# A change to a kernel

A Trainium2 kernel in raw Bass for eight cores. Each change is traced through the code before it is run; then its result is given, and at the end why.

## The inputs

From the reference program:

~~~python
kernel_name = 'mk_vit_tower_d2_tok_img256_r4_ace20c'
~~~

The reference program's inputs, by name, type and shape, before any split over the cores:

~~~text
x: float32 [16, 64, 128, 64]
L0_tok_W: float32 [64, 1152]
L0_attn_w_qkv: float32 [64, 192]
L0_attn_b_qkv: float32 [192]
L0_attn_w_proj: float32 [64, 64]
L0_attn_b_proj: float32 [64]
L0_ffn_gate_w: float32 [64, 16]
L0_ffn_gate_b: float32 [16]
L0_ffn_w1: float32 [16, 64, 128]
L0_ffn_b1: float32 [16, 128]
L0_ffn_w2: float32 [16, 128, 64]
L0_ffn_b2: float32 [16, 64]
L0_ffn_gamma: float32 [64]
L0_ffn_beta: float32 [64]
L1_attn_w_qkv: float32 [192, 64]
L1_attn_w_proj: float32 [64, 64]
L1_attn_b_proj: float32 [64]
L1_ffn_W_fx: float32 [64, 512]
L1_ffn_b_fx: float32 [512]
L1_ffn_W_x: float32 [64, 512]
L1_ffn_b_x: float32 [512]
L1_ffn_W_slice: float32 [64, 64]
L1_ffn_b_slice: float32 [64]
L1_ffn_W_q: float32 [64, 64]
L1_ffn_W_k: float32 [64, 64]
L1_ffn_W_v: float32 [64, 64]
L1_ffn_W_out: float32 [512, 64]
L1_ffn_b_out: float32 [64]
L1_ffn_temperature: float32 [1, 8, 1, 1]
~~~

## The kernel

This version passes the check below. Parts that the changes do not touch are left out, as marked.

~~~python
from contextlib import ExitStack
import numpy as np
import concourse.bass as bass
from concourse import mybir
ALU = mybir.AluOpType
ACT = mybir.ActivationFunctionType
AX = mybir.AxisListType
F32 = mybir.dt.float32
BF16 = mybir.dt.bfloat16
BF = np.dtype("bfloat16")
EPS = 1e-5
CORES = 8
NB = 2
P = 128
C = 64
T = 1024
# ... lines 17 to 21 left out
class Misc:
    def __init__(self, bank):
        self.bank, self.free = bank, None
    def take(self, pe):
        if self.free is not None:
            pe.wait_ge(*self.free)
def wide(v):
    return v.unsqueeze(2).broadcast_to([P, v.shape[1], C])
def dve_centre(dve, x, xc, xsq, sums, squares, sem, at, stages=range(5)):
    for stage in stages:
        if stage:
            dve.wait_ge(sem, at + stage)
# ... lines 34 to 46 left out
class Norm:
    def __init__(self, nc, ctx):
        def sb(n, shape, dt=F32):
            return ctx.enter_context(nc.sbuf_tensor(f"norm_{n}", shape, dt))
        def sem(n):
            return ctx.enter_context(nc.semaphore(f"norm_{n}"))
# ... lines 53 to 55 left out
        self.rest = sb("rest", [P, NT, C])
# ... lines 57 to 86 left out
    def act_x1(self, act, n, k):
# ... lines 88 to 91 left out
        act.activation(self.x12[:, :, 0, :], xn, ACT.Copy).then_inc(self.x1_done, 1)
        act.activation(self.x13[:, :, 0, :], xn, ACT.Copy).then_inc(self.x1_done, 1)
    def pool_split(self, pool, n, k):
        xn = self.split_source(n, k)
        pool.wait_ge(self.x1_done, 2 * k + 2)
        pool.tensor_tensor(self.x12[:, :, 1, :], xn, self.x12[:, :, 0, :], ALU.subtract).then_inc(self.split_done, 1)
        pool.tensor_tensor(self.rest[:], xn, self.x12[:, :, 0, :], ALU.subtract).then_inc(self.split_done, 1)
# ... lines 99 to 110 left out
    def act_keep(self, act, n, k, misc, which):
        xt = (self.xt12, self.xt13)[which][n % 2]
# ... lines 113 to 115 left out
def split3(eng, src, parts, rest, sem, at):
    eng.tensor_copy(parts[0], src).then_inc(sem, 1)
    eng.wait_ge(sem, at + 1)
    eng.tensor_tensor(rest, src, parts[0], ALU.subtract).then_inc(sem, 1)
    eng.wait_ge(sem, at + 2)
    eng.tensor_copy(parts[1], rest).then_inc(sem, 1)
    eng.wait_ge(sem, at + 3)
    eng.tensor_tensor(rest, rest, parts[1], ALU.subtract).then_inc(sem, 1)
    eng.wait_ge(sem, at + 4)
    eng.tensor_copy(parts[2], rest).then_inc(sem, 1)
    eng.wait_ge(sem, at + 5)
# ... lines 127 to 130 left out
def embed_phase(nc, ctx, mem, banks, norm, H, io):
    xs, ab, w18, dft, mw, ii = mem["xs"], mem["ab"], mem["w18"], mem["dft"], mem["mw"], mem["ii"]
    fold = banks[:, 6, :].rearrange("p (o k) -> p o k", o=C)
    halves = banks[:, 0:2, :].rearrange("p h (n v) -> p h n v", n=8)
    idle = banks[:, 5, :]
    both = banks[:, 2:4, :].rearrange("p h (b a c) -> p h b a c", b=NB, a=4)
    def sem(n):
        return ctx.enter_context(nc.semaphore(f"tok_{n}"))
# ... lines 139 to 141 left out
    def sync(sp):
        def step(what, b, arg):
            if what == "load":
                if b == 0:
                    sp.dma_start(w18[:], io["w18"]).then_inc(s_const, 16)
                    sp.dma_start(dft[:], io["dft"]).then_inc(s_const, 16)
                    sp.dma_start(ii[:], io["ii"]).then_inc(s_const, 16)
                for nh, rows in enumerate((slice(0, 9), slice(9, 17))):
                    sp.dma_start(xs[b][:, rows], io["x"][b][:, rows]).then_inc(x_loaded[b][nh], 16)
        return step
    def tensor(pe):
        def keep_warm(n):
            zeros = norm.x12[:].rearrange("p t k c -> p (t k c)")
# ... lines 155 to 217 left out
class AttentionPlan:
    GH = 4
    QT = 4
    def __init__(self, heads, hd, causal, early, parts, lead, fetched, begin, free):
        self.heads, self.hd, self.causal = heads, hd, causal
# ... lines 223 to 226 left out
        self.at = [(k, kt) for k, (_, _, qh) in enumerate(self.units) for kt in range(4 * qh + 4 if causal else NT)]
# ... lines 228 to 232 left out
        self.before = [sum(len(m) for m in self.maxima[:k]) for k in range(len(self.units) + 1)]
        listed = [(k, m) for k in range(len(self.units)) for m in range(len(self.maxima[k]))]
        self.first = [listed[early * i // parts:early * (i + 1) // parts] for i in range(parts)]
        self.first_ends = {k: next(i for i in range(parts) if early * (i + 1) // parts >= end)
                           for k, end in enumerate(self.before[1:]) if end <= early}
# ... lines 238 to 243 left out
    def spread(self, todo, lead, fetched, begin):
# ... lines 245 to 250 left out
        for g in range(len(self.at)):
# ... lines 252 to 258 left out
            while n < len(todo) and owed >= load[n] / 2 and g >= needs[n]:
                owed -= load[n]
                here.append(todo[n])
                n += 1
            owed = min(owed, 0.0) if n < len(todo) and g < needs[n] else owed
            found.append(here)
        return found
    def width(self, g):
        k, kt = self.at[g]
# ... lines 268 to 270 left out
    def last(self, g):
        return g + 1 == len(self.at) or self.at[g + 1][0] != self.at[g][0]
# ... lines 273 to 276 left out
        return [k for k, last in self.found_by.items() if last == g]
def attention_phase(nc, ctx, mem, banks, misc, norm, H, name, plan, item, io, h_ready, earlier, banks_free):
    heads, hd, causal = plan.heads, plan.hd, plan.causal
    GH, R, PACK, QT, U, STEPS = plan.GH, plan.R, plan.PACK, plan.QT, plan.U, plan.STEPS
    units, maxima, width = plan.units, plan.maxima, plan.width
    SCALE = float(hd) ** -0.5
    PROBS = mem["probs"].shape[1] // GH
    SCORES = 3
    scores_t = banks[:, 0:SCORES, :]
# ... lines 286 to 291 stand in the diff
    xn, xt, qk32, rest, parts = mem["xn"], mem["xt"], mem["qk32"], mem["rest"], mem["parts"]
    yy, yt, ot, rden = mem["yy"], mem["yt"], mem["ot"], mem["rden"]
    mxp, mneg, mrest, mparts_all, mrows = mem["mxp"], mem["mneg"], mem["mrest"], mem["mparts"], mem["mrows"]
    mparts = mparts_all[:].rearrange("p (a k j q) -> p a k j q", a=PACK, k=3, j=GH // PACK)
    ident, identb, mask = mem["ident"], mem["identb"], mem["mask"]
    def sb(n, shape, dt=F32):
        return ctx.enter_context(nc.sbuf_tensor(f"{name}_{n}", shape, dt))
    def sem(n):
        return ctx.enter_context(nc.semaphore(f"{name}_{n}"))
    wqk = sb("wqk", [P, 2, P])
    wv = sb("wv", [P, P])
    wp = sb("wp", [P, P])
# ... lines 304 to 309 stand in the diff
    xt_ready, xt_kept = sem("xt_ready"), sem("xt_kept")
    qk_ready, qk_kept, v_ready, v_kept = sem("qk_ready"), sem("qk_kept"), sem("v_ready"), sem("v_kept")
    parted, stack_written = sem("parted"), [sem(f"stack_written{half}") for half in range(2)]
    keys_written = [sem(f"keys_written{half}") for half in range(2)] if item == 0 else []
    stack_read = [[sem(f"stack_read{i}_{half}") for half in range(2)] for i in range(NB)]
    max_ready, max_done, mpath = sem("max_ready"), sem("max_done"), sem("mpath")
    mrow_ready, mrow_kept, mrow_loaded = sem("mrow_ready"), sem("mrow_kept"), sem("mrow_loaded")
    st_ready, exp_done, pv_done, ot_kept = sem("st_ready"), sem("exp_done"), sem("pv_done"), sem("ot_kept")
    o_ready, den_done, y_done = sem("o_ready"), sem("den_done"), sem("y_done")
    yt_ready, yt_kept, proj_ready, h_done = sem("yt_ready"), sem("yt_kept"), sem("proj_ready"), sem("h_done")
    loads = [(wqk, "wqk"), (wv, "wv"), (wp, "wp"), (bqk, "bqk"), (bv, "bv"), (bp, "bp")]
    if item == 0:
        loads += [(ident, "ident"), (identb, "identb"), (mask, "mask")]
    NCONST = 16 * len(loads)
# ... lines 324 to 330 stand in the diff
            for a in range(PACK):
                q_rows = stack[b, half, 0].rearrange("r (t a) x -> a r t x", a=PACK)[a]
                k_rows = stack[b, half, 1].rearrange("r (t a) x -> a r t x", a=PACK)[a]
                sp.dma_start(qs[b][64 * a:64 * a + R, half], q_rows).then_inc(stack_read[b][half], 16)
                sp.dma_start(ks[b][64 * a:64 * a + R, half, 0:heads].rearrange("p (t a) x -> p t a x", a=PACK)[:, :, a],
                             k_rows).then_inc(stack_read[b][half], 16)
        def send_rows(k):
            b, h0, qh = units[k]
            sp.wait_ge(mrow_kept, k + 1)
            for a in range(PACK):
                r0, t0, n = 64 * a + 6 * hd, h0 // PACK, GH // PACK
                sp.dma_start(qs[b][r0:r0 + 3, qh, t0:t0 + n], mrows[3 * QT * n * a:3 * QT * n * (a + 1), :])\
                  .then_inc(mrow_loaded, 16)
        def step(what, b, arg):
# ... lines 345 to 350 stand in the diff
                                     io["mfill"][side].rearrange("r h (f x) -> f (r h) x", f=2)).then_inc(s_fill, 16)
            elif what == "stack":
                for side in range(1 if POOL_STORES and b == 0 else 2):
                    store(sp, b, arg, side, stack_written[arg])
            elif what == "fetch":
                fetch(b, arg)
            elif what == "rows":
                send_rows(arg)
            elif what == "do":
                for k in plan.ended(b * STEPS + arg - 2):
                    send_rows(k)
            elif what == "end":
                sp.wait_ge(mrow_loaded, 16 * PACK * U * NB)
        return step
    POOL_STORES = item == 0
    def store(eng, b, half, side, written):
        src = parts[64 * side:64 * side + 64, :, 512 * half:512 * half + 512]
        rows = stack[b, half, side, 0:6 * hd].rearrange("(g d) h t -> (d h) g t", d=hd)
        eng.wait_ge(parted, 8 * b + 4 * half + 4)
        if side == 0:
            groups = (src[:, 0:1].broadcast_to([64, 3, 512]), src[:, 1:2].broadcast_to([64, 2, 512]), src[:, 2:3])
        else:
            groups = (src[:, 0:3], src[:, 0:2], src[:, 0:1])
# ... lines 374 to 382 stand in the diff
        eng.tensor_tensor(parts[:, 1, s], qk32[:, s], parts[:, 0, s], ALU.subtract).then_inc(parted, 1)
        eng.tensor_tensor(rest[:, s], qk32[:, s], parts[:, 0, s], ALU.subtract).then_inc(parted, 1)
        eng.wait_ge(parted, at + 2)
        eng.tensor_tensor(parts[:, 2, s], rest[:, s], parts[:, 1, s], ALU.subtract).then_inc(parted, 2)
    def gpsimd(pool):
        def step(what, b, arg):
            if what == "ln" and 4 in arg[1]:
                norm.pool_ln(pool, item + b, arg[0])
            elif what == "stack" and POOL_STORES and b == 0:
                store(pool, b, arg, 1, keys_written[arg])
            elif what == "parts" and arg[1] == "pool":
                split_qk(pool, b, arg[0])
            elif what == "consts":
                if PACK == 2:
                    for i in range(2):
                        pool.memset(qs[i][:].bitcast(F32), 0.0).then_inc(s_zero, 1)
                        pool.memset(ks[i][:].bitcast(F32), 0.0).then_inc(s_zero, 1)
        return step
    def scalar(act_e):
        def maxima_rows(k):
            act_e.wait_ge(mrow_ready, k + 1)
            if k:
                act_e.wait_ge(mrow_loaded, 16 * PACK * k)
            act_e.activation(mrows[:], short[:].bitcast(BF16)[0:GH * 3 * QT, 0:P], ACT.Copy).then_inc(mrow_kept, 1)
        def keep_out(g):
            k = plan.at[g][0]
            act_e.wait_ge(pv_done, g + 1)
            if k:
                act_e.wait_ge(o_ready, k)
            act_e.activation(ot[:], out_t, ACT.Copy).then_inc(ot_kept, 1)
        def exponentials(g):
            w, slot = width(g)[1], g % PROBS
            if g >= PROBS:
                act_e.wait_ge(pv_done, g + 1 - PROBS)
            for j in range(GH):
                n = GH * g + j
                act_e.wait_ge(st_ready, n + 1)
                act_e.activation(probs[:, GH * slot + j, 0:w], scores_t[:, n % SCORES, 0:w], ACT.Exp,
                                 scale=SCALE).then_inc(exp_done, 1)
        def step(what, b, arg):
            if what == "xt":
                act_e.wait_ge(xt_ready, 2 * b + arg + 1)
                src = way(b, arg).bank[:, 0:2 * P].rearrange("p (a c) -> p a c", a=2)
                act_e.activation(xt[:, 2 * arg:2 * arg + 2], src, ACT.Copy).then_inc(xt_kept, 1)
            elif what == "qk":
                if b:
                    act_e.wait_ge(parted, 8 * b - 4 + 4 * arg)
                    wait_stored(act_e, b - 1, arg)
                if b == 0:
                    act_e.wait_ge(s_const, NCONST)
                act_e.wait_ge(qk_ready, 2 * b + arg + 1)
                src = way(b, arg).bank[:].rearrange("p (e a c) -> p a e c", e=2, a=2)
                half = slice(512 * arg, 512 * arg + 512)
                dst = qk32[:, half].rearrange("p (a e c) -> p a e c", a=2, e=2)
# ... lines 437 to 442 stand in the diff
                g = b * STEPS + arg
                exponentials(g)
                for k in plan.ended(g - 2):
                    maxima_rows(k)
                if g and plan.last(g - 1):
                    keep_out(g - 1)
            elif what == "finish":
                keep_out(NB * STEPS - 1)
            elif what == "yt":
                act_e.wait_ge(yt_ready, b + 1)
                act_e.activation(yt[:], short[:].rearrange("p (a c) -> p a c", a=4), ACT.Copy).then_inc(yt_kept, 1)
        return step
    def tensor(pe):
        K = P if PACK == 2 else R
        fetched = []
        def maximum(k, m):
            b, h0, qh = units[k]
            qt, kh, j, w = maxima[k][m]
            n = plan.before[k] + m
            out, before = banks[:, plan.bank[n], :], plan.bank_before[n]
            if before is not None:
                pe.wait_ge(max_done, before + 1)
# ... lines 465 to 471 stand in the diff
                          ks[b][0:K, kh, hh, 0:w], start=True, stop=not diag)
            if diag:
                r = pe.matmul(out[:, w - P:w], identb[:], mask[:, 0, :], start=False, stop=True)
            r.then_inc(max_ready, 1)
        def maxima_rows(k):
            pe.wait_ge(mpath, 5 * k + 5)
            misc.take(pe)
            pe.transpose(short[:].bitcast(BF16)[0:GH * 3 * QT, 0:P], mparts_all[:], identb[:]).then_inc(mrow_ready, 1)
            misc.free = (mrow_kept, k + 1)
        def products(g):
            k, kt = plan.at[g]
            b, h0, qh = units[k]
            q0, w, _ = width(g)
            pe.wait_ge(exp_done, GH * g + GH)
            if g == 0:
                pe.wait_ge(max_done, plan.early)
# ... lines 488 to 490 left out
            for j in range(GH):
                r = pe.matmul(out_t[32 * j:32 * j + 32, q0 - 512 * qh:512], vv[b][:, kt, h0 + j, :],
                              probs[:, GH * slot + j, 0:w], start=(kt == 0), stop=plan.last(g),
                              skip_group_check=True)
            r.then_inc(pv_done, 1)
        def score(g, j):
            k, kt = plan.at[g]
            b, h0, qh = units[k]
# ... lines 499 to 503 left out
            r = pe.matmul(into, ks[b][0:K, kt // 4, h0 + j, P * (kt % 4):P * (kt % 4) + P],
                          qs[b][0:K, qh, (h0 + j) // PACK, q0 - 512 * qh:512], start=True, stop=not diag)
# ... lines 506 to 508 left out
        def find(g, part):
            for granule in plan.granules(g, part, 4):
                maximum(*granule)
        def step(what, b, arg):
            if what == "xt":
                if b == 0:
                    pe.wait_ge(s_const, NCONST)
                pe.wait_ge(norm.xn_done, 2 * (item + b) + arg + 1)
                way(b, arg).take(pe)
                for a in range(2):
                    t = 4 * arg + 2 * a
                    r = pe.transpose(way(b, arg).bank[:, P * a:P * a + P],
                                     xn[:, t:t + 2, :].rearrange("p a c -> p (a c)"), ident[:])
                r.then_inc(xt_ready, 1)
                way(b, arg).free = (xt_kept, 2 * b + arg + 1)
            elif what == "qk":
                way(b, arg).take(pe)
                for e in range(2):
                    r = pe.matmul(way(b, arg).bank[:, 256 * e:256 * e + 256], wqk[:, e, :],
# ... lines 528 to 533 stand in the diff
                    r = pe.matmul(short[:, P * a:P * a + P], xt[:, a, :], wv[:], start=True, stop=True)
                r.then_inc(v_ready, 1)
                misc.free = (v_kept, b + 1)
            elif what == "max0":
                if arg == 0:
                    opening[1].take(pe)
                    if earlier is not None:
                        pe.wait_ge(*earlier)
                for granule in plan.first[arg]:
                    maximum(*granule)
            elif what == "rows":
                maxima_rows(arg)
            elif what == "do":
                g = b * STEPS + arg
                k, kt = plan.at[g]
# ... lines 549 to 554 left out
                for j in range(GH - 1):
# ... lines 556 to 558 left out
                for ended in plan.ended(g - 2):
# ... lines 560 to 589 left out
    def vector(dve):
        def maximum(k, m):
# ... lines 592 to 594 left out
            dve.tensor_reduce(mxp[:, k % 4, j, qt % QT, kh:kh + 1], banks[:, plan.bank[n], 0:w], AX.X, ALU.max)\
               .then_inc(max_done, 1)
        def maxima_parts(k, stage):
# ... lines 598 to 600 left out
            if stage == 0:
                dve.wait_ge(max_done, plan.before[k + 1])
                halves = 1 if causal and units[k][2] == 0 else 2
# ... lines 604 to 615 left out
        def step(what, b, arg):
            h = H[:, b]
            if what == "consts":
                if earlier is None:
                    for i in range(2):
                        dve.memset(vv[i][:, :, 0:heads], 0.0).then_inc(v_set, 1)
# ... lines 622 to 624 left out
                for i in range(2):
                    dve.memset(vv[i][:, :, 0:heads, hd:hd + 1], 1.0).then_inc(v_set, 1)
                dve.wait_ge(v_set, 4 if earlier is None else 2)
            elif what == "ln":
# ... lines 629 to 631 left out
                norm.dve_ln(dve, item + b, half, stages, h[:, 4 * half:4 * half + 4])
            elif what == "scale":
                if b:
                    dve.wait_ge(xt_ready, 2 * b)
                elif earlier is not None:
                    dve.wait_ge(*earlier)
                norm.dve_scale(dve, item + b, arg, xn[:, 4 * arg:4 * arg + 4])
            elif what == "bias":
                if b == 0:
                    dve.wait_ge(s_const, NCONST)
# ... lines 642 to 648 stand in the diff
                        vv[b][:, t:t + 4, 0:heads, 0:hd],
                        short[:, C * t:C * t + 4 * C].rearrange("p (t h d) -> p t h d", t=4, h=heads),
                        bv[:].rearrange("p (h d) -> p h d", h=heads).unsqueeze(1).broadcast_to([P, 4, heads, hd]),
                        ALU.add)
                r.then_inc(v_kept, 1)
            elif what == "max0":
                for granule in plan.first[arg]:
                    maximum(*granule)
            elif what == "rows":
                for stage in range(5):
                    maxima_parts(arg, stage)
            elif what == "do":
                g = b * STEPS + arg
                here, ended = plan.granules(g, 0, 1), plan.ended(g - 1)
# ... lines 663 to 668 left out
            elif what == "sec":
                k = b * U + arg
                _, h0, qh = units[k]
                dve.wait_ge(o_ready, k + 1)
                src = short[:].rearrange("p (t j x) -> p t j x", t=4, j=GH)
                dve.reciprocal(rden[:], src[:, :, :, hd]).then_inc(den_done, 1)
                dve.wait_ge(den_done, k + 1)
                y = yy[b][:, 4 * qh:4 * qh + 4, h0 * hd:(h0 + 4) * hd]
                dve.tensor_tensor(y.rearrange("p t (j d) -> p t j d", j=GH), src[:, :, :, 0:hd],
                                  rden[:].unsqueeze(3).broadcast_to([P, 4, GH, hd]), ALU.mult).then_inc(y_done, 1)
            elif what == "proj":
                dve.wait_ge(proj_ready, b + 1)
                dve.wait_ge(bias_added, b + 1)
                dve.tensor_tensor(h, h, short[:].rearrange("p (t c) -> p t c", t=NT), ALU.add).then_inc(h_done, 1)
# ... lines 683 to 686 left out
def moe_phase(nc, ctx, mem, banks, misc, norm, H, item, io, h_ready, banks_free):
# ... lines 688 to 700 left out
    def sem(n):
        return ctx.enter_context(nc.semaphore(f"moe_{n}"))
# ... lines 703 to 715 left out
    def sync(sp):
        def step(what, b, arg):
            if what == "loads":
                sp.wait_ge(*mem["free"])
                for dst, key in small:
                    sp.dma_start(dst[:], io[key]).then_inc(s_const, 16)
                sp.dma_start(w1f[:], io["w1"]).then_inc(s_w1, 16)
                sp.dma_start(w2[:], io["w2"]).then_inc(s_w2, 16)
                sp.dma_start(sel[:], io["sel"]).then_inc(s_w2, 16)
        return step
    def gpsimd(pool):
        def add_pair(b, p):
            if p % 8:
# ... lines 729 to 732 left out
                pool.tensor_tensor(yt[:, half, :], yt[:, half, :], yw[:, p % 2, :], ALU.add).then_inc(pair_added, 1)
# ... lines 734 to 756 left out
    def scalar(a):
        def step(what, b, arg):
# ... lines 759 to 765 left out
            elif what == "gt":
                a.wait_ge(gt_ready, b + 1)
                a.activation(gt[b][:], short[:].bitcast(BF16)[:, 0:512].rearrange("p (t q) -> p t q", t=4),
                             ACT.Copy).then_inc(gt_kept, 1)
            elif what == "do":
# ... lines 771 to 778 left out
                if s % 2:
# ... lines 780 to 783 left out
                    a.activation(ws[:, p % 2, :], wb, ACT.Copy).then_inc(w_kept, 1)
# ... lines 785 to 858 left out
    def vector(dve):
# ... lines 860 to 864 left out
        def largest(b, at, src, k):
            revs = rev[:].unsqueeze(1).broadcast_to([P, NT, E])
            top_wait(b, at, dve.tensor_reduce(top[:, k, :], src[:], AX.X, ALU.max))
            top_wait(b, at + 1, dve.tensor_tensor(tmp[:], src[:], e16(top[:, k, :]), ALU.is_equal))
            top_wait(b, at + 2, dve.tensor_tensor(tmp[:], tmp[:], revs, ALU.mult))
            top_wait(b, at + 3, dve.tensor_reduce(top[:, 2 + k, :], tmp[:], AX.X, ALU.max))
            top_wait(b, at + 4, dve.tensor_tensor(hit[k][:], revs, e16(top[:, 2 + k, :]), ALU.is_equal))
# ... lines 872 to 883 left out
        def step(what, b, arg):
# ... lines 885 to 906 left out
            elif what == "top1":
                largest(b, 7, logit2, 1)
                top_wait(b, 12, dve.tensor_tensor(top[:, 4, :], top[:, 1, :], top[:, 0, :], ALU.subtract))
            elif what == "top2":
                dve.wait_ge(exp_ready, b + 1)
                top_wait(b, 13, dve.tensor_scalar(top[:, 6, :], top[:, 5, :], 1.0, None, ALU.add))
# ... lines 913 to 916 left out
                top_wait(b, 18, dve.tensor_tensor(gate[:], hit[0][:], hit[1][:], ALU.add))
# ... lines 918 to 931 left out
            elif what in ("joined0", "joined1"):
# ... lines 933 to 937 left out
                dve.tensor_tensor(y[:, s], mo, norm.xn[b][:, s, 0:C], ALU.add).then_inc(y_done, 1)
# ... lines 939 to 942 left out
            elif what == "yscale":
# ... lines 944 to 954 left out
                dve.tensor_tensor(H[:, b, s], H[:, b, s], y[:, s], ALU.add).then_inc(h_done, 1)
# ... lines 956 to 966 left out
def slice_phase(nc, ctx, mem, banks, misc, norm, H, item, io, out, h_ready, mem_free, xn_free, maxima_done,
# ... lines 968 to 975 left out
    wxt, wx0, wsl, temp, wfx, pick, wq, wk, wvt, wo, bo, wxs, wxr, wsp, wvo = (
        mem[n] for n in "wxt wx0 wsl temp wfx pick wq wk wvt wo bo wxs wxr wsp wvo".split())
    (mx, ls, es, rs, wn, wt, xw, rn, st, qt, wqk, vo, sa, sx, at, zz, ot, res) = (
        mem[n] for n in "mx ls es rs wn wt xw rn st qt wqk vo sa sx at zz ot res".split())
    ident, identb = mem["ident"], mem["identb"]
    def sem(n):
        return ctx.enter_context(nc.semaphore(f"sl_{n}"))
# ... lines 983 to 1003 left out
    def sync(sp):
        def step(what, b, arg):
            if what == "loads":
                sp.wait_ge(*mem_free)
                for dst, key in loads:
                    sp.dma_start(dst[:], io[key]).then_inc(s_const, 16)
            elif what == "add_h":
                for half in range(2):
                    sp.wait_ge(h_added, 2 * b + half + 1)
# ... lines 1013 to 1015 left out
            elif what == "finish":
                sp.wait_ge(out_written, 32 * NB)
        return step
    def gpsimd(pool):
# ... lines 1020 to 1025 left out
        def step(what, b, arg):
            if what == "loads":
                pool.wait_ge(*mem_free)
                for k, rows in enumerate((xw[:], vo[:])):
                    pool.memset(rows, 0.0).then_inc(zeroed, 1)
# ... lines 1031 to 1036 left out
            elif what == "fold_x":
                pool.wait_ge(s_const, NCONST)
                others = wxt[0:C].rearrange("p h (s c) -> p (h s) c", s=2)[:, :, 0:C - 1]
                pool.tensor_tensor(others, others, wx0[:].unsqueeze(2).broadcast_to([C, 2 * NH, C - 1]),
                                   ALU.subtract).then_inc(less_first, 1)
# ... lines 1042 to 1065 left out
    def scalar(a):
# ... lines 1067 to 1071 left out
        def step(what, b, arg):
# ... lines 1073 to 1078 left out
            elif what == "sums":
                a.wait_ge(zeroed, 5)
                a.wait_ge(xw_ready, b + 1)
                a.activation(xw[0:C + 1], xwp[0:C + 1, :], ACT.Copy).then_inc(xw_kept, 1)
            elif what == "qk":
                a.wait_ge(pe_result, NPE * b + 2)
                a.activation(flat(qt[:]), mb[:, 0:HG // 2], ACT.Copy).then_inc(act_result, 2)
# ... lines 1086 to 1094 left out
            elif what == "turn_p":
                a.wait_ge(pe_result, NPE * b + 5)
                a.activation(flat(at[:]), ma[:, 0:256], ACT.Copy).then_inc(act_result, 2)
            elif what == "spread_out":
                for half, side in enumerate(sides):
                    a.wait_ge(spread_ready, 2 * b + half + 1)
                    a.activation(ot[side], otp[side, :], ACT.Copy).then_inc(ot_kept, 1)
# ... lines 1102 to 1117 left out
    def tensor(pe):
# ... lines 1119 to 1139 left out
        def step(what, b, arg):
# ... lines 1141 to 1183 left out
            elif what == "v_out":
                if b:
                    pe.wait_ge(ot_kept, 2 * b)
                for h in range(NH):
                    side = sides[h % 2]
# ... lines 1189 to 1191 left out
            elif what == "scores":
                pe.wait_ge(act_result, NACT * b + 2)
                for h in range(NH):
                    side = sides[h % 2]
# ... lines 1196 to 1251 left out
    def vector(dve):
        def sums(n):
            dve.wait_ge(es_ready, n + 1)
            dve.tensor_reduce(rs[:, n % 2, 0, :], by_head(es[:, n % 2, :]), AX.X, ALU.add).then_inc(summed, 1)
            dve.wait_ge(summed, 2 * n + 1)
            dve.reciprocal(rs[:, n % 2, 1, :], rs[:, n % 2, 0, :]).then_inc(summed, 1)
        def step(what, b, arg):
# ... lines 1259 to 1302 left out
            elif what == "fold_qk":
                dve.wait_ge(folded, 3)
                dve.tensor_copy(wqk[:], short[:, 0:C]).then_inc(ready_step, 1)
# ... lines 1306 to 1329 left out
def tower_order():
    order = []
    def put(phase, b, *steps):
        for s in steps:
            what, arg = s if isinstance(s, tuple) else (s, None)
            order.append((phase, what, b, arg))
    def spread(phase, b, n, between, first=0):
        at = {}
        for place, side, image, *steps in between:
            at.setdefault(place, []).append((side, image, steps))
        for g in range(first, n):
            for side, image, steps in at.get(g, []):
                put(side, image, *steps)
            put(phase, b, ("do", g))
        for side, image, steps in at.get(n, []):
            put(side, image, *steps)
    def closing(phase, b, *places):
        last = (PLAN0 if phase == "attn0" else PLAN1).U - 1
        return [(places[0], phase, b, ("sec", last)), (places[1], phase, b, "yt"), (places[2], phase, b, "proj")]
    def opening(b, ln_places, *places):
# ... lines 1350 to 1352 left out
    def ln(phase, b, half, *places):
        if len(places) == 1:
            return [(places[0], phase, b, ("ln", (half, range(5))))]
        return [(place, phase, b, ("ln", (half, (stage,)))) for stage, place in enumerate(places)]
    def now(steps):
        for _, phase, b, *what in steps:
            put(phase, b, *what)
    put("attn0", 0, "consts")
    put("tok", 0, "load")
    put("attn0", 0, "loads")
    put("tok", 1, "load")
    put("tok", 0, ("halves", 0), ("halves", 1), "join")
    for stage in range(5):
# ... lines 1366 to 1386 stand in the diff
           (5, 5, 7, 8, 9), 10, 10, 13, 14, 15, 14, 17, 18, 19, 24) + [(9, "attn0", 1, ("sec", 0)),
           (10, "attn0", 1, ("sec", 1)), (18, "attn0", 1, ("sec", 2))])
    put("attn0", 1, "finish")
    spread("moe", 0, 32, closing("attn0", 1, 2, 3, 5) + opening(1,
           (5, 6, 7, 7, 7), 8, 9, 12, 13, 15, 15, 18, 20, 23, 26) + [(10, "attn1", 0, "consts"),
           (23, "moe", 0, "joined0"), (24, "moe", 0, ("yln", 0)), (25, "moe", 0, ("yscale", 0))]
           + ln("attn1", 0, 0, 26) + [(28, "attn1", 0, ("scale", 0)), (30, "attn1", 0, ("xt", 0)),
           (31, "attn1", 0, ("qk", 0)), (31, "attn1", 0, ("parts", (0, "pool")), ("stack", 0))])
# ... lines 1395 to 1401 stand in the diff
           + ln("attn1", 1, 0, 26) + [(26, "attn1", 1, ("scale", 0)), (30, "attn1", 1, ("xt", 0)),
           (31, "attn1", 1, ("qk", 0)), (31, "attn1", 1, ("parts", (0, "dve")), ("stack", 0))])
    put("moe", 1, "finish")
    A = PLAN1.STEPS
# ... lines 1406 to 1412 stand in the diff
           (8, "slice", 0, "x1"), (10, "attn1", 1, ("sec", 0)), (11, "slice", 0, "turn0"), (12, "slice", 0, "turn1"),
           (13, "slice", 0, ("do", 0)), (13, "slice", 0, ("do", 1)), (14, "slice", 0, ("do", 2)),
           (14, "slice", 0, ("do", 3)), (15, "slice", 0, ("do", 4)), (15, "slice", 0, ("do", 5)),
           (16, "slice", 0, ("do", 6))])
    put("attn1", 1, "finish")
    spread("slice", 0, 16, closing("attn1", 1, 7, 8, 9) + ln("slice", 1, 0, 9, 9, 10, 10, 10)
           + ln("slice", 1, 1, 9, 9, 10, 10, 10) + [(10, "slice", 1, "scale"), (10, "slice", 1, "x1"),
           (12, "slice", 0, "bias"), (14, "slice", 1, "turn0"), (15, "slice", 1, "turn1")], 7)
    spread("slice", 1, 16, [(3, "slice", 1, "bias"), (5, "slice", 0, "sums"), (7, "slice", 0, "means"),
           (8, "slice", 0, "qk", "v_out"), (11, "slice", 0, "scores"), (12, "slice", 0, "exps"),
           (13, "slice", 0, "turn_p"), (14, "slice", 0, "outputs"), (16, "slice", 0, "spread_out")])
    put("slice", 1, "tail")
    put("slice", 0, "add_h")
    put("slice", 1, "sums", "means", "qk", "v_out", "scores", "exps", "turn_p", "outputs", "spread_out", "add_h",
        "finish")
    put("attn0", 0, "end")
    put("attn1", 0, "end")
# ... lines 1430 to 1432 left out
PLAN0 = AttentionPlan(8, 8, True, early=28, parts=7, lead=5, fetched=(13, 15), begin=0, free=(4, 5, 6))
PLAN1 = AttentionPlan(4, 16, False, early=52, parts=26, lead=3, fetched=(3, 10), begin=3, free=(4, 5))
# ... lines 1435 to 1441 left out
def vit_tower_kernel(nc, io, out):
    with ExitStack() as ctx:
        def sb(n, shape, dt=F32, scope=ctx):
            return scope.enter_context(nc.sbuf_tensor(n, shape, dt))
        H = sb("h", [P, NB, NT, C])
        banks = ctx.enter_context(nc.psum_tensor("banks", [P, 8, 512], F32))
# ... lines 1448 to 1450 left out
        with ExitStack() as scope:
            tok = dict(xs=[sb(f"tok_x{i}", [P, 17, 4, C], scope=scope) for i in range(2)],
# ... lines 1453 to 1507 left out
            attn["qs"] = [sb(f"attn_qs{i}", [P, 2, 4, T // 2], BF16, scope) for i in range(2)]
            attn["ks"] = [sb(f"attn_ks{i}", [P, 2, 8, T // 2], BF16, scope) for i in range(2)]
# ... lines 1510 to 1560 left out
def _padded(w, rows=128):
# ... lines 1562 to 1564 left out
def _twice_on_diagonal(w):
    out = np.zeros((128, 128), np.float32)
    out[:64, :64] = w
    out[64:, 64:] = w
    return out
def _tok_arrays(x, W):
    B = x.shape[0]
    xe = np.concatenate([x, np.repeat(x[:, :, -1:], 8, 2)], 2)
    f, t = np.arange(9)[:, None], np.arange(16)[None]
    dft = np.concatenate([np.cos(2 * np.pi * f * t / 16), -np.sin(2 * np.pi * f * t / 16)]) / 4
    w = np.zeros((FOLDS * FOLD, 18, 64), np.float32)
    w[:64] = W.reshape(64, 18, 64)
    dft = dft.reshape(18, 2, 2, 4).transpose(0, 2, 1, 3).reshape(18, 2, 8).astype(np.float32)
    diagonal = np.zeros((FOLD, 18, 2, FOLD, 8), np.float32)
    for o in range(FOLD):
        diagonal[o, :, :, o] = dft
    return dict(x=xe.reshape(B, 64, 17, 2, 4, 64).transpose(0, 3, 1, 2, 4, 5).reshape(B, 128, 17, 4, 64),
                w18=w.reshape(FOLDS, FOLD * 18, 64).transpose(1, 0, 2),
                dft=diagonal.reshape(FOLD * 18, 2, FOLD * 8),
                ii=np.concatenate([np.eye(64, dtype=np.float32)] * 2))
def _attn_arrays(w_qkv, b_qkv, w_proj, b_proj, heads, hd):
    C = 64
    def by_channel(w):
        return w.reshape(w.shape[0], heads, hd).transpose(0, 2, 1).reshape(w.shape[0], C)
    qk = np.concatenate([by_channel(w_qkv[:, :C]), by_channel(w_qkv[:, C:2 * C])], 1)
    wqk = np.zeros((128, 2, 128), np.float32)
    wqk[:64, 0] = qk
    wqk[64:, 1] = qk
    b = b_qkv[None]
    i = np.arange(128)
# ... lines 1595 to 1601 stand in the diff
def _moe_arrays(gate_w, gate_b, w1, b1, w2, b2, gamma, beta):
    w1t = w1.transpose(1, 0, 2)
    b2rows = np.zeros((128, 2, 64), np.float32)
    sel = np.zeros((128, 2, 8, 128), BF)
    for h in range(2):
        for k in range(3):
            b2rows[64 * h + 16 * k:64 * h + 16 * k + 16, h] = b2
            for e in range(16):
                sel[64 * h + 16 * k + e, h, e // 2, 64 * (e % 2):64 * (e % 2) + 64] = 1
    return dict(w1=np.concatenate([w1t, w1t], 0), b1=b1.T, w2=w2.transpose(1, 0, 2), b2=b2rows,
                gw=np.concatenate([gate_w, gate_w], 0), gb=_rows(gate_b), gamma=_rows(gamma), beta=_rows(beta),
                rev=_rows(16 - np.arange(16, dtype=np.float32)), sel=sel,
                ii=np.concatenate([np.eye(64, dtype=np.float32)] * 2), identb=np.eye(128).astype(BF))
def _slice_arrays(W_fx, b_fx, W_x, b_x, W_slice, b_slice, W_q, W_k, W_v, W_out, b_out, temperature):
    wx = W_x.reshape(64, 8, 64).transpose(2, 1, 0)
    wxt = np.zeros((65, 8, 2, 64), np.float32)
    wxt[:64, :, :, :63] = wx[:, :, None, 1:]
    wxt[:64, :, :, 63] = b_x.reshape(8, 64).T[:, :, None]
    wxt[64, :, :, 63] = 1
    wx0 = np.repeat(wx[:, :, 0], 2, 1)
    pick = np.zeros((128, 64), np.float32)
    pick[64], pick[EPS_ROW] = 1, 1e-5
    return dict(wxt=wxt.reshape(65, 8, 128), wx0=wx0,
                wsl=np.concatenate([W_slice, b_slice[None]]), temp=_rows(temperature.reshape(8)),
                wfx=_padded(np.concatenate([W_fx, b_fx[None]])).reshape(128, 8, 64),
                wq=W_q.T, wk=W_k.T, wvt=W_v.T, wo=W_out.reshape(8, 64, 64).transpose(1, 0, 2),
                bo=_rows(b_out), pick=pick, ident=np.eye(128, dtype=np.float32),
                identb=np.eye(128).astype(BF))
def kernel(**inputs):
# ... lines 1631 to 1636 left out
    phases = dict(
        tok=_tok_arrays(a["x"], a["L0_tok_W"]),
        attn0=_attn_arrays(*group("L0_attn_", "w_qkv b_qkv w_proj b_proj"), 8, 8),
        moe=_moe_arrays(*group("L0_ffn_", "gate_w gate_b w1 b1 w2 b2 gamma beta")),
        attn1=_attn_arrays(w_qkv1.T, np.zeros(192, np.float32), w_proj1.T, b_proj1, 4, 16),
        slice=_slice_arrays(*group("L1_ffn_", "W_fx b_fx W_x b_x W_slice b_slice W_q W_k W_v W_out b_out "
                                   "temperature")))
    nc = bacc.Bacc("TRN2", target_bir_lowering=False, num_devices=CORES)
    shared, io = {}, {}
    for phase, named in phases.items():
        io[phase] = {}
        for n, v in named.items():
            shape = v.shape if (phase, n) != ("tok", "x") else (v.shape[0] // CORES,) + v.shape[1:]
            shared[f"{phase}_{n}_dram"] = np.ascontiguousarray(v)
            io[phase][n] = nc.dram_tensor(f"{phase}_{n}_dram", shape, mybir.dt.from_np(v.dtype),
# ... lines 1652 to 1658 left out
~~~

## The check

Each version is built for the chip and then run in the instruction-level simulator with its race detector on. The run must end, and the outputs must be finite and agree with the reference within bounds. A version can fail by a data race, a semaphore race, a deadlock, NaN or inf, wrong values, a read of memory that it has not written, or a refusal by the build. The simulator fills memory that was never written with NaN and refuses most reads of bytes that still belong to an earlier tile.

## Change 1, to the kernel above

~~~diff
--- before.py
+++ after.py
@@ -286,6 +286,10 @@
     out_t = banks[:, 6, :]
     short = misc.bank
     opening = [misc, Misc(banks[:, 4, :]) if item == 0 else misc]
+    EXPAND = item == 0
+    EX_BANKS = (5, 6, 4)
+    def expanded_here(b, half):
+        return EXPAND and b == 0 and half == 0
     def way(b, half):
         return misc if b else opening[half]
     qs, ks, vv, probs = mem["qs"], mem["ks"], mem["vv"], mem["probs"]
@@ -304,6 +308,10 @@
     bqk = sb("bqk", [P, 1])
     bv = sb("bv", [P, C])
     bp = sb("bp", [P, C])
+    if EXPAND:
+        pickq = sb("pickq", [P, heads // 2, 3, P], BF16)
+        ones3 = sb("ones3", [P, 1])
+        s_pick, ex_ready, ex_act, ex_dve = sem("pick"), sem("ex_ready"), sem("ex_act"), sem("ex_dve")
     stack = nc.dram_tensor(f"{name}_stack", [NB, 2, 2, R, heads, T // 2], BF16, kind="Internal").ap()
     s_const, s_fill, s_zero = sem("const"), sem("fill"), sem("zero")
     bias_added, v_set = sem("bias_added"), sem("v_set")
@@ -324,7 +332,7 @@
     def sync(sp):
         def fetch(b, half):
             wait_stored(sp, b, half)
-            if b == 0 and half == 0:
+            if b == 0 and half == (1 if EXPAND else 0):
                 sp.wait_ge(s_fill, 32 * NB)
                 if PACK == 2:
                     sp.wait_ge(s_zero, 4)
@@ -345,6 +353,9 @@
             if what == "loads":
                 for dst, key in loads:
                     sp.dma_start(dst[:], io[key]).then_inc(s_const, 16)
+                if EXPAND:
+                    sp.dma_start(pickq[:], io["pickq"]).then_inc(s_pick, 16)
+                    sp.dma_start(ones3[:], io["ones3"]).then_inc(s_pick, 16)
                 for side in range(2):
                     for i in range(NB):
                         sp.dma_start(stack[i, :, side, 6 * hd:R].rearrange("f r h x -> f (r h) x"),
@@ -374,9 +385,14 @@
         for at, group in zip((slice(0, 3), slice(3, 5), slice(5, 6)), groups):
             eng.dma_start(rows[:, at], group).then_inc(written, 16)
     def wait_stored(eng, b, half):
-        if POOL_STORES:
+        if expanded_here(b, half):
+            eng.wait_ge(ex_ready, heads)
+            return
+        if POOL_STORES and half:
             eng.wait_ge(keys_written[half], 48)
-        eng.wait_ge(stack_written[half], 96 * (b + 1) - (48 if POOL_STORES else 0))
+        eng.wait_ge(stack_written[half], 96 * (b + 1) - (0 if not EXPAND else 48 if half else 96))
+    def expand_plan(u):
+        return [(side, t) for t in (2 * u, 2 * u + 1) for side in (1, 0)]
     def split_qk(eng, b, half):
         s, at = slice(512 * half, 512 * half + 512), 8 * b + 4 * half
         eng.wait_ge(qk_kept, 4 * b + 2 * half + 2)
@@ -437,6 +453,18 @@
                 top = parts[:, 0, half].rearrange("p (a e c) -> p a e c", a=2, e=2)
                 act_e.activation(dst, src, ACT.Identity, bias=bqk[:, 0:1]).then_inc(qk_kept, 1)
                 act_e.activation(top, src, ACT.Identity, bias=bqk[:, 0:1]).then_inc(qk_kept, 1)
+            elif what == "expand":
+                for i, (side, t) in enumerate(expand_plan(arg)):
+                    if side:
+                        act_e.wait_ge(s_pick, 32)
+                        act_e.wait_ge(s_zero, 4)
+                        act_e.wait_ge(ex_ready, 4 * arg + i + 1)
+                        act_e.activation(ks[0][0:C, 0, 2 * t], banks[0:C, EX_BANKS[(4 * arg + i) % 3], :], ACT.Identity,
+                                         bias=ones3[0:C, 0:1]).then_inc(ex_act, 1)
+                    elif t % 2 == 0:
+                        act_e.wait_ge(ex_ready, 4 * arg + i + 1)
+                        act_e.activation(qs[0][:, 0, t], banks[:, EX_BANKS[(4 * arg + i) % 3], :], ACT.Copy)\
+                             .then_inc(ex_act, 1)
             elif what == "rows":
                 maxima_rows(arg)
             elif what == "do":
@@ -465,7 +493,13 @@
             hh = h0 + j
             diag = causal and kh == qt // 4
             for half in (qt // QT, kh):
-                if (b, half) not in fetched:
+                if expanded_here(b, half):
+                    if (b, half, h0) not in fetched:
+                        u = h0 // GH
+                        pe.wait_ge(ex_act, 3 * u + 3)
+                        pe.wait_ge(ex_dve, 3 * u + 3)
+                        fetched.append((b, half, h0))
+                elif (b, half) not in fetched:
                     pe.wait_ge(stack_read[b][half], 16 * 2 * PACK)
                     fetched.append((b, half))
             r = pe.matmul(out[:, 0:w], qs[b][0:K, qt // QT, hh // PACK, P * (qt % QT):P * (qt % QT) + P],
@@ -528,6 +562,20 @@
                                   xt[:, 2 * arg:2 * arg + 2].rearrange("p a c -> p (a c)"), start=True, stop=True)
                 r.then_inc(qk_ready, 1)
                 way(b, arg).free = (qk_kept, 4 * b + 2 * arg + 2)
+            elif what == "expand":
+                pe.wait_ge(parted, 4)
+                pe.wait_ge(s_pick, 32)
+                opening[1].take(pe)
+                for i, (side, t) in enumerate(expand_plan(arg)):
+                    n, rows = 4 * arg + i, slice(C * side, C * side + C)
+                    if n >= 3:
+                        was = n - 3
+                        pe.wait_ge(ex_act, (0, 1, 2, 3, 3, 4, 5, 6, 6)[was + 1])
+                        pe.wait_ge(ex_dve, (0, 1, 1, 2, 3, 4, 4, 5, 6)[was + 1])
+                    for k in range(3):
+                        r = pe.matmul(banks[:, EX_BANKS[n % 3], :], pickq[rows, t, k, :], parts[rows, k, 0:512],
+                                      start=(k == 0), stop=(k == 2))
+                    r.then_inc(ex_ready, 1)
             elif what == "v":
                 misc.take(pe)
                 for a in range(4):
@@ -642,7 +690,18 @@
                 dve.tensor_tensor(h, h, bp[:].unsqueeze(1).broadcast_to([P, NT, C]), ALU.add).then_inc(bias_added, 1)
             elif what == "parts" and arg[1] == "dve":
                 split_qk(dve, b, arg[0])
-            elif what == "v":
+            elif what == "expand":
+                for i, (side, t) in enumerate(expand_plan(arg)):
+                    if side:
+                        dve.wait_ge(s_pick, 32)
+                        dve.wait_ge(s_zero, 4)
+                        dve.wait_ge(ex_ready, 4 * arg + i + 1)
+                        dve.tensor_scalar(ks[0][C:P, 0, 2 * t + 1], banks[C:P, EX_BANKS[(4 * arg + i) % 3], :],
+                                          ones3[C:P, 0:1], None, ALU.add).then_inc(ex_dve, 1)
+                    elif t % 2:
+                        dve.wait_ge(ex_ready, 4 * arg + i + 1)
+                        dve.tensor_copy(qs[0][:, 0, t], banks[:, EX_BANKS[(4 * arg + i) % 3], :]).then_inc(ex_dve, 1)
+            elif what == "v_add":
                 dve.wait_ge(v_ready, b + 1)
                 for t in range(0, NT, 4):
                     r = dve.tensor_tensor(
@@ -1366,21 +1425,24 @@
         put("attn0", 0, ("ln", (0, (stage,))), ("ln", (1, (stage,))))
     put("attn0", 0, ("scale", 0), ("scale", 1))
     put("tok", 1, ("halves", 0))
-    put("attn0", 0, ("xt", 0), ("xt", 1), ("qk", 0), ("qk", 1), ("parts", (0, "dve")), ("stack", 0),
-        ("parts", (1, "dve")), ("stack", 1), ("fetch", 0), ("fetch", 1), "v", "bias")
-    put("tok", 1, ("halves", 1), "join")
+    put("attn0", 0, ("xt", 0), ("xt", 1), ("qk", 0), ("qk", 1), "v", ("parts", (0, "dve")), ("expand", 0),
+        ("parts", (1, "pool")), ("stack", 1), ("fetch", 1))
     for i in range(len(PLAN0.first)):
+        if i == PLAN0.first_ends[0]:
+            put("attn0", 0, ("expand", 1))
         put("attn0", 0, ("max0", i))
         for k, end in PLAN0.first_ends.items():
             if i == end:
-                put("attn0", 0, ("rows", k))
+                put("attn0", 0, ("rows", k), "v_add")
+                put("tok", 1, ("halves", 1), "join")
+                put("attn0", 0, "bias")
     put("moe", 0, "loads")
     A = PLAN0.STEPS
     spread("attn0", 0, A, ln("attn0", 1, 0, 4, 4, 5, 5, 6) + ln("attn0", 1, 1, 4, 4, 5, 5, 6)
            + [(7, "attn0", 1, ("scale", 0), ("scale", 1)), (8, "attn0", 1, ("xt", 0)),
            (9, "attn0", 1, ("qk", 0), ("parts", (0, "pool")), ("stack", 0)), (10, "attn0", 1, ("xt", 1)),
            (11, "attn0", 1, ("fetch", 0), ("qk", 1), ("parts", (1, "pool")), ("stack", 1)),
-           (12, "attn0", 1, "v", "bias"), (13, "attn0", 1, ("fetch", 1)), (6, "attn0", 0, ("sec", 0)),
+           (12, "attn0", 1, "v", "v_add", "bias"), (13, "attn0", 1, ("fetch", 1)), (6, "attn0", 0, ("sec", 0)),
            (13, "moe", 0, "weights"), (10, "attn0", 0, ("sec", 1)), (17, "attn1", 0, "loads"),
            (18, "attn0", 0, ("sec", 2))])
     spread("attn0", 1, A, closing("attn0", 0, 2, 3, 4) + opening(0,
@@ -1395,7 +1457,7 @@
     spread("moe", 1, 32, [(4, "attn1", 0, ("fetch", 0)), (4, "moe", 0, "joined1"), (4, "moe", 0, ("yln", 1)),
            (5, "moe", 0, ("yscale", 1))] + ln("attn1", 0, 1, 5) + [(7, "attn1", 0, ("scale", 1)),
            (9, "attn1", 0, ("xt", 1)), (10, "attn1", 0, ("qk", 1)), (10, "attn1", 0, ("parts", (1, "dve"))),
-           (10, "attn1", 0, ("stack", 1)), (11, "attn1", 0, "v"), (12, "attn1", 0, ("fetch", 1)),
+           (10, "attn1", 0, ("stack", 1)), (11, "attn1", 0, "v", "v_add"), (12, "attn1", 0, ("fetch", 1)),
            (13, "attn1", 0, "bias"), (22, "moe", 1, "joined0"), (24, "moe", 1, ("yln", 0)),
            (25, "moe", 1, ("yscale", 0))] + [(MAXIMA_AT[i], "attn1", 0, ("max0", i)) for i in range(len(PLAN1.first))]
            + [(MAXIMA_AT[end] + 3, "attn1", 0, ("rows", k)) for k, end in PLAN1.first_ends.items()]
@@ -1406,7 +1468,7 @@
     spread("attn1", 0, A, [(0, "attn1", 1, ("fetch", 0)), (1, "moe", 1, "joined1"), (1, "moe", 1, ("yln", 1)),
            (3, "moe", 1, ("yscale", 1))] + ln("attn1", 1, 1, 3) + [(4, "attn1", 1, ("scale", 1)),
            (5, "attn1", 1, ("xt", 1)), (6, "attn1", 1, ("qk", 1)), (6, "attn1", 1, ("parts", (1, "dve"))),
-           (6, "attn1", 1, ("stack", 1)), (7, "attn1", 1, "v", "bias"), (8, "attn1", 1, ("fetch", 1)),
+           (6, "attn1", 1, ("stack", 1)), (7, "attn1", 1, "v", "v_add", "bias"), (8, "attn1", 1, ("fetch", 1)),
            (8, "slice", 0, "loads"), (14, "slice", 0, "fold_x"), (11, "attn1", 0, ("sec", 0))])
     spread("attn1", 1, A, [(0, "slice", 0, "fold_v", "fold_qk", "weights")] + closing("attn1", 0, 2, 3, 4)
            + ln("slice", 0, 0, 5, 6, 6, 6, 7) + ln("slice", 0, 1, 5, 5, 6, 6, 7) + [(7, "slice", 0, "scale"),
@@ -1595,7 +1657,17 @@
     ahead = np.where(i[None, :] > i[:, None], np.float32(-1e30), np.float32(0))
     fill = np.zeros((2, 3, heads, 1024), BF)
     fill[1] = 1
-    return dict(wqk=wqk, wv=_twice_on_diagonal(w_qkv[:, 2 * C:]), wp=_twice_on_diagonal(w_proj),
+    pick = np.zeros((2, hd, heads, heads // 2, 3, 2, 8, 8), BF)
+    ones3 = np.zeros((2, 64, 1), np.float32)
+    ones3[:, 6 * hd:6 * hd + 3] = 1
+    if hd == 8:
+        for side, groups in enumerate(((0, 0, 0, 1, 1, 2), (0, 1, 2, 0, 1, 0))):
+            for g, k in enumerate(groups):
+                for h in range(heads):
+                    for d in range(hd):
+                        pick[side, d, h, h // 2, k, h % 2, g, d] = 1
+    extra = dict(pickq=pick.reshape(128, heads // 2, 3, 128), ones3=ones3.reshape(128, 1)) if hd == 8 else {}
+    return dict(extra, wqk=wqk, wv=_twice_on_diagonal(w_qkv[:, 2 * C:]), wp=_twice_on_diagonal(w_proj),
                 bqk=np.concatenate([by_channel(b[:, :C]), by_channel(b[:, C:2 * C])], 1).reshape(128, 1),
                 bv=_rows(b_qkv[2 * C:]), bp=_rows(b_proj), ident=np.eye(128, dtype=np.float32),
                 identb=np.eye(128).astype(BF), mask=np.stack([ahead, ahead.T], 1).astype(BF), mfill=fill)
~~~

### Trace

1. Hunks in the diff's order.
- Setup: `EX_BANKS = (5, 6, 4)` and `expanded_here`, for item 0, image 0, half 0.
- New tiles `pickq` [128,4,3,128] bf16 and `ones3` [128,1]; semaphores `s_pick`, `ex_ready`, `ex_act`, `ex_dve`.
- `fetch`: the fill and zero waits move to half 1 for item 0.
- Loads: two DMAs on `s_pick`, 32 in total.
- `wait_stored`: new counts, and `ex_ready >= heads` for the expanded half.
- Scalar, tensor and vector get an `expand` step; `maximum` waits on `ex_act` and `ex_dve`.
- Vector `v` becomes `v_add`.
- Order: image 0's second split moves to `("parts", (1, "pool"))`, `expand` replaces store and fetch 0, and tok 1's second half moves after `rows`.
- `_attn_arrays`: builds `pick` and `ones3`.

2. Does the selection matrix reproduce the stack? `pick` flattens to rows (side, d, h) and columns (a, g, d). The old store used rows "(g d)" and source "(d h)". Query groups 0,0,0,1,1,2 equal the old broadcasts of part 0 three times, part 1 twice and part 2 once. Key groups 0,1,2,0,1,0 equal `src[:, 0:3]`, `src[:, 0:2]`, `src[:, 0:1]`. For g = 5, d = 7, a = 1 the column is 64+47 = 111, below the three rows at 112..114. Keys need 1 in rows 48..50, and `ones3[:, 6*hd:6*hd+3] = 1` supplies that as bias or addend. Queries get 0 there, as `mfill[0]` did. The layout agrees.

3. Zeros in `qs[0]` and `ks[0]`: are they ordered before the new writes? `expand_plan(0)` is (1,0),(0,0),(1,1),(0,1). Its first entry has side 1, so both ACT and DVE execute `wait_ge(s_zero, 4)` before any query write. Pool's four memsets supply exactly 4. PE sees them through `ex_act` and `ex_dve`. Half 1 by DMA still waits for `s_zero` under the changed condition.

4. Counts of the ring of three banks. Per n: n=0 ACT and DVE, n=1 ACT, n=2 both, n=3 DVE. Cumulative ACT is 1,2,3,3, then 4,5,6,6; DVE is 1,1,2,3, then 4,4,5,6. At n=3, was=0: the tables give 1 and 1. At n=7, was=4: they give 4 and 4. Both match. `3*u + 3` in `maximum` is 3 then 6, and `ex_ready` ends at 8 = `heads`.

5. ACT and DVE read one bank together for a key: is that a collision? ACT takes partitions 0..63, DVE 64..127. The Trainium skill's PSUM page separates accesses per bank and 32-partition quadrant, so these are disjoint. Each matmul group opens with `start=(k == 0)` and covers 512 fp32 columns, one bank. Operands of both sides start at rows 0 or 64 alike.

6. Store counts. Image 0 half 0 has no store. Half 1 gets 48 from Pool on `keys_written[1]` and 48 from SP on `stack_written[1]`; the wait is 96-48 = 48. Image 1 half 1 waits 192-48 = 144 = 48+96. Image 1 half 0 waits 192-96 = 96. For `attn1` the subtraction is 0. All agree.

7. The moved split: who increments `parted`, and who orders them? Before, image 0 ran both halves on DVE, one after the other. Now DVE runs half 0 (at = 0) and Pool runs half 1 (at = 4). The code is `eng.wait_ge(qk_kept, 4 * b + 2 * half + 2)` followed directly by the two subtractions with `.then_inc(parted, 1)`, then `eng.wait_ge(parted, at + 2)`, then one increment of 2. The hunk covers lines 374 to 382 completely, and the printed text resumes with the first subtraction, so no wait on `parted` stands at the head of the function.

Pool's trip: wait `qk_kept >= 4`, +1, +1, wait 6, +2. DVE's trip: wait `qk_kept >= 2`, +1, +1, wait 2, +2. Both add to one semaphore.

8. Can anything make Pool start after DVE's fourth increment? `qk_kept` 4 comes from ACT's `("qk", 1)`. For b = 0 ACT's waits there are `s_const` and `qk_ready`; the `parted` wait stands under `if b:`. PE's `("qk", 1)` takes `way(0, 1)`, which is `opening[1]`, freed by `xt_kept`, not by the split. In order on PE, `expand` comes after `("qk", 1)`, so PE's `parted` wait holds nothing back either. Pool's earlier work, `consts` and `ln`, does not depend on DVE's split of half 0. No path leads from DVE's split to Pool's first increment.

9. Consequences with numbers. DVE's `wait_ge(parted, 2)` may be met by Pool's two, or by one of each, while DVE's own `rest` or `parts[:, 1]` is incomplete. The skill's VectorE page says that the drain between operations does not make a same-engine read after write safe, so that wait is needed. PE's `pe.wait_ge(parted, 4)` may be met by two from DVE and two from Pool, before `parts[:, 2, 0:512]` is written; `expand` then reads stale bytes. Pool's own wait for 6 is met by DVE's 4 plus both of its own; no hang follows, since these reach 6.

DVE has a lead: it can start after ACT's first half, while Pool needs two more activations. A lead is no ordering.

10. Was the mixed use elsewhere already present? In `attn1`, image 0 uses Pool for half 0 and DVE for half 1. There many moe steps on Pool and DVE lie between the two, with DVE's `joined1` step between them; the handshake lines are left out. That arrangement lends nothing to the new placement, where the splits are adjacent.

11. `v` on PE now precedes `expand`, and DVE's `v_add` follows `rows`. PE's `maxima_rows(0)` calls `misc.take`, waiting `v_kept >= 1`. DVE runs its five stages, then `v_add`; PE waits on both without DVE's printed lines needing PE's transpose. No cycle is visible. `way(0,0)` is the misc bank, released by `qk_kept` before `v`.

12. Reuse of banks 4 to 6 by `expand` 1. `early=28, parts=7` gives four maxima per part; a causal first half with four heads has 16, so part 3 ends unit 0 and `expand` 1 precedes it. PE's expansion waits on `ex_act` and `ex_dve` but not on `max_done`, and part 3 does not wait for the last expanded banks to be drained. Whether early maxima sit in those banks depends on `plan.bank`, whose lines are left out. This stays open.

13. Weighing. Arithmetic, layout and counts hold. The finding of steps 7 to 9 holds in the program's ordering itself: two engines increment `parted` unordered, and intermediate waits at 2 and 4 can be met by either. The bank reuse of step 12 is only possible, and a data race on `parts` is a consequence of the same wait. The forecast is that the detector rejects the version for a semaphore race on `parted`.

Verdict before the run: it fails with a semaphore race (chance of passing: 10 in 100).

### Result

The version failed with a semaphore race.

~~~text
SemaphoreRace: DVE (I-5241) waits for semaphore $135 attn0_parted >= 2, which can be met by DVE (I-5239) (incremented it to 1), DVE (I-5240) (incremented it to 2) and also by Pool (I-251) (incremented it to 3), Pool (I-252) (incremented it to 4): on hardware the wait may pass after either.
~~~

## Trying a fix

Steps 7 to 9 found this. DVE (I-5241) is the half-0 wait `parted >= 2`; DVE I-5239 and I-5240 supply its two counts, and Pool I-251 and I-252 are half 1's two unordered subtractions. A wait for `at` before them orders every split after its predecessor, whichever engine runs it.

~~~diff
--- before.py
+++ after.py
@@ -397,4 +397,6 @@
         s, at = slice(512 * half, 512 * half + 512), 8 * b + 4 * half
         eng.wait_ge(qk_kept, 4 * b + 2 * half + 2)
+        if at:
+            eng.wait_ge(parted, at)
         eng.tensor_tensor(parts[:, 1, s], qk32[:, s], parts[:, 0, s], ALU.subtract).then_inc(parted, 1)
         eng.tensor_tensor(rest[:, s], qk32[:, s], parts[:, 0, s], ALU.subtract).then_inc(parted, 1)
~~~

Each split adds 4, so Pool's half 1 starts at 4, after all of DVE's half 0; the waits for 2, 4 and 6 then have one set of sources. Every earlier split stands earlier in the order, so no cycle is added. The open risk is step 12: expansion 1 writes banks 4 to 6 without a wait on `max_done`, and part 3 follows without a wait for its drains. That may now show as a data race. Chance of passing: 42 in 100.

The patched version stopped with an error in the simulator.

~~~text
RuntimeError: Attempt to read from psum tensor banks but that data is in the middle of an accumulation group. 
~~~

### A second try, on top of the first

The first fault is gone; another it hid now shows. The message names neither reader nor bank. It fits step 12: parts 0 to 2 issue 12 maxima, then `("expand", 1)` writes banks 6, 4, 5 for n = 4, 5, 6. Its table waits cover only earlier expansions, while DVE may still reduce maxima 9 to 11, likely in `free=(4, 5, 6)`. Each expansion stays open from `k == 0` to `k == 2`. Then part 3 adds no wait on `ex_act` or `ex_dve`, so a diagonal maximum, open with `stop=not diag`, can start in a bank whose expansion n = 5, 6 or 7 is still being copied. PE must wait for those 12 maxima before expanding and for both drains afterwards. The PE step is the place, as it owns every write in both handovers.

~~~diff
--- before.py
+++ after.py
@@ -569,4 +569,6 @@
                 pe.wait_ge(s_pick, 32)
                 opening[1].take(pe)
+                if arg:
+                    pe.wait_ge(max_done, sum(len(m) for m in plan.first[:plan.first_ends[0]]))
                 for i, (side, t) in enumerate(expand_plan(arg)):
                     n, rows = 4 * arg + i, slice(C * side, C * side + C)
@@ -579,4 +581,6 @@
                                       start=(k == 0), stop=(k == 2))
                     r.then_inc(ex_ready, 1)
+                pe.wait_ge(ex_act, 3 * arg + 3)
+                pe.wait_ge(ex_dve, 3 * arg + 3)
             elif what == "v":
                 misc.take(pe)
~~~

The sum is 4 + 4 + 4 = 12, reached before DVE enters its second expansion; the drain counts are 3 and then 6, the totals of the two readers. DVE and ACT take these steps in the same order as PE, so no cycle appears. `maxima_rows(0)` then waits for `mpath`, which follows maximum 16. What remains open is the moved second half of tok 1, whose waits are left out. Chance of passing: 66 in 100.

The patched version passed the check.

The pass confirms the waits around `("expand", 1)` together with the first try's wait; neither new hunk was run alone, nor was the patched version run on a chip. That early maxima use the expansion's banks stays a guess at the left-out `plan.bank` lines, and the runs do not show which of the two handovers stopped the first patched version. Neither message comes back. The wait for `at` gives up the overlap of Pool's half-1 split with DVE's half-0 split, which one semaphore per half would keep.

## Why change 1 failed

The deciding rule comes from the first message: a count which other, unordered increments can reach does not show that the intended work is done. An increment that a wait does not count is harmless when it is ordered after that wait, or after the increments that the wait counted; here Pool's were ordered after neither. In the passing kernel both halves of image 0 in `attn0` ran on DVE, one after the other in one queue, so the second split's increments came after the first split's waits.

The second rule concerns PSUM: data in a bank may be overwritten only when its last reader is done. The simulator also refused a read of data inside an open accumulation group. The chip allows such a read of a partial sum when it is synchronised, but nothing ordered these handovers. The counts of the ring of three banks order one expansion against another. They do not by themselves order an expansion against the maxima before and after it. Before change 1 no expansion stood among the early maxima.

On hardware the first fault could give a wrong result: `rest` or `parts[:, 1, s]` could be read early, and the VectorE page says the drain does not make a same-engine read after write safe. No run shown here produced wrong values.

The trace in hindsight. The forecast was right, and for the reported cause: steps 7 to 9 decided it. Step 9's early release of PE's wait for 4 follows from the same code but is not in the message. Step 12 named a second doubt, reuse of banks by `("expand", 1)`, and left it open because the lines for `plan.bank` are left out; the first run stopped before settling it. With the semaphore repaired, the next run stopped at a read inside an open accumulation group, and the patched version, with waits on both sides of the expansion, passed. That bears step 12 out as far as the runs can, though the message names no bank or reader. Step 13 called the reuse only possible; it deserved more weight. Step 10 also leaned on left-out handshakes.

To carry over. When a change moves one of two pieces of work that share a counting semaphore to another engine, check for every wait on it, including the intermediate ones, whether increments of the other engine that nothing orders could meet it; program order on one queue no longer separates them. When it also puts new work into banks that other work may use, check the handover on both sides.
